# A change to a kernel

A Trainium2 kernel in raw Bass. Each change is traced through the code before it is run; then its result is given, and at the end why.

## The inputs

From the reference program:

~~~python
kernel_name = 'mk_gnn_resnorm_d2_gnn_r32_673f43'
_drawn_inputs = setup_inputs
def setup_inputs(seed: int=0):
    np.random.seed(seed)
    _w = jnp.asarray
    def _rec_inputs():
        import jax
        import jax.numpy as jnp
        _gk = jax.random.key(seed)
        x = 0.5001 + 0.2887 * jax.random.normal(jax.random.fold_in(_gk, 1), (3125, 128), jnp.float32)
        _s = jax.random.randint(jax.random.fold_in(_gk, 2), (50000,), 0, 3125, jnp.int32)
        _d = jax.random.randint(jax.random.fold_in(_gk, 3), (50000,), 0, 3125, jnp.int32)
        _loop = jnp.arange(3125, dtype=jnp.int32)
        src = jnp.concatenate([_s, _d, _loop])
        dst = jnp.concatenate([_d, _s, _loop])
        _o = jnp.argsort(dst, stable=True)
        src = src[_o]
        dst = dst[_o]
        edge_type_9 = jax.random.randint(jax.random.fold_in(_gk, 12), (103125,), 0, 9, jnp.int32)
        return (x, src, dst, edge_type_9)
    x, src, dst, edge_type_9 = _rec_inputs()
    def _L0_gnn_setup():
        import jax, jax.numpy as jnp
        import numpy as np
        N_NODES = 50000
        HIDDEN = 128
        N_REL = 9
        N_LAYERS = 3
        N_EDGES = 18750
        key = jax.random.key(seed)
        k1, k2, k3, k4, k5 = jax.random.split(key, 5)
        edge_index = jax.random.randint(k1, (2, N_EDGES), 0, N_NODES, dtype=jnp.int64 if jax.config.jax_enable_x64 else jnp.int32)
        edge_type = jax.random.randint(k2, (N_EDGES,), 0, N_REL, dtype=edge_index.dtype)
        embeddings = jax.random.uniform(k3, (N_NODES, HIDDEN), dtype=jnp.float32)
        weights = jax.random.uniform(k4, (N_LAYERS, N_REL, HIDDEN, HIDDEN), dtype=jnp.float32)
        biases = jax.random.uniform(k5, (N_LAYERS, N_REL, HIDDEN), dtype=jnp.float32)
        return {'edge_index': edge_index, 'edge_type': edge_type, 'embeddings': embeddings, 'weights': weights, 'biases': biases}
    _L0_gnn_all = _L0_gnn_setup()
    _L0_gnn_in = {k: v for k, v in _L0_gnn_all.items() if k in ('weights', 'biases')}
    del _L0_gnn_all
    def _L1_gnn_setup():
        import jax, jax.numpy as jnp
        import numpy as np
        N_NODES = 1250
        N_EDGES = 20000
        D_FEAT = 128
        key = jax.random.key(seed)
        k1, k2, k3, k4 = jax.random.split(key, 4)
        x = jax.random.normal(k1, (N_NODES, D_FEAT), dtype=jnp.float32)
        beta = jax.random.uniform(k2, (1,), dtype=jnp.float32)
        row = jax.random.randint(k3, (N_EDGES,), 0, N_NODES)
        col = (row + 1 + jax.random.randint(k4, (N_EDGES,), 0, N_NODES - 1)) % N_NODES
        edge_index = jnp.stack([row, col]).astype(jnp.int64)
        return {'x': x, 'beta': beta, 'edge_index': edge_index}
    _L1_gnn_all = _L1_gnn_setup()
    _L1_gnn_in = {k: v for k, v in _L1_gnn_all.items() if k in ('beta',)}
    del _L1_gnn_all
    return {'x': x, 'src': src, 'dst': dst, 'edge_type_9': edge_type_9, 'L0_gnn_weights': _L0_gnn_in['weights'], 'L0_gnn_biases': _L0_gnn_in['biases'], 'L1_gnn_beta': _L1_gnn_in['beta']}
def setup_inputs(seed=0):
    import zlib
    import numpy as np
    out = dict(_drawn_inputs(seed))
    spreads = {}
    factors = {}
    for name, (base, spread) in spreads.items():
        noise = np.random.default_rng([zlib.crc32(name.encode()), seed]).standard_normal(out[name].shape)
        drawn = base * np.exp(spread * noise) if base else spread * noise
        out[name] = jnp.asarray(drawn.astype(out[name].dtype))
    for name, factor in factors.items():
        out[name] = (out[name] * factor).astype(out[name].dtype)
    return out
~~~

## The kernel

This version passes the check below. Parts that the changes do not touch are left out, as marked.

~~~python
from contextlib import ExitStack
import concourse.bass as bass
from concourse import mybir
F32 = mybir.dt.float32
BF16 = mybir.dt.bfloat16
I32 = mybir.dt.int32
I16 = mybir.dt.int16
ALU = mybir.AluOpType
ACT = mybir.ActivationFunctionType
AX = mybir.AxisListType
P = 128
U = 8
HALF = 4
G = 2
RING = 24
BIG = 1.0e30
EPS = 1e-05
NO_ROW = 999
def gnn_program(nc, x, src, dst, edge_type, weights, biases, beta, out):
    N, D = x.shape
    E = src.shape[0]
    L, R = weights.shape[0], weights.shape[1]
    NB = -(-N // P)
    NP = NB * P
    LAST = N - (NB - 1) * P
    RF = R * D
    ET = -(-E // (P * U)) * U
    FULL = E // ET
    REST = E - FULL * ET
    assert D == P and FULL == P - 1 and G == 2
    NK = NB + 1
    PAD_ROW = NB * P
    GP = G * P
    NT = -(-(E + NB * (GP - 1)) // GP * G // U) * U
    NG = NT // G
    TW = NT + RING
    SLACK = P * ET - E
    assert (E + NB * (GP - 1)) // GP * G <= NT and NT + G * -(-SLACK // GP) <= TW
    SG = RING // G
    LEAD = NG % SG
    assert LEAD > 5 and RING % HALF == 0 and LEAD * G % HALF == 0
    PAYS = 4
    HL = 2 * D + 4
    G3 = 3 * D
    XC = RF // G3
    XB = 5
    XU = 5
    assert NB % XU == 0 and RF % G3 == 0
    table = nc.dram_tensor("sorted_edges", (P * TW, PAYS), I32, kind="Internal").ap()
    xt = nc.dram_tensor("x_of_type", (R * NP, D), F32, kind="Internal").ap()
    yt = nc.dram_tensor("attended_rows", (NP, HL), F32, kind="Internal").ap()
    with ExitStack() as ctx:
        def sb(name, shape, dt=F32):
            return ctx.enter_context(nc.sbuf_tensor(name, shape, dt))
        def sem(name):
            return ctx.enter_context(nc.semaphore(name))
        nodes = sb("nodes", [P, NB, D])
        wsb = sb("wsb", [P, L * R, D])
        bias = sb("bias", [P, L * RF])
        hT = sb("hT", [P, NP])
        ident = sb("ident", [P, P])
        identb = sb("identb", [P, P], BF16)
        zerob = sb("zerob", [P, 512], BF16)
        iota_r = sb("iota_r", [P, P])
        srt = sb("srt", [P, TW, PAYS], I32)
        rowf = sb("rowf", [P, TW])
        blk = sb("blk", [P, TW])
        blki = sb("blki", [P, TW], I32)
        betab = sb("betab", [P, 1])
        idx = sb("idx", [P, RING], I32)
        oh = sb("oh", [P, U, P])
        sm = sb("sm", [P, 12, NK])
        smi = sb("smi", [P, 2, NK], I32)
        REGION = 27 * 1024
        region = sb("region", [P, REGION])
        used = [0]
        def part(words, dt=F32):
            a = region[:, used[0]:used[0] + words]
            used[0] += words
            assert used[0] <= REGION, used[0]
            return a if dt == F32 else a.bitcast(dt)
# ... lines 82 to 88 left out
        tmp, tmpi = blk[:, 0:ET], blki[:, 0:ET]
        srci, dsti, typei = (hT[:, n * ET:(n + 1) * ET].bitcast(I32) for n in range(3))
        used[0] = 0
        grow = part(U * D).rearrange("p (u d) -> p u d", u=U)
# ... lines 93 to 95 left out
        gat = part(RING * HL).rearrange("p (u w) -> p u w", u=RING)
        rows = part(NB * HL).rearrange("p (b w) -> p b w", b=NB)
        acc = part(NB * (D + 1)).rearrange("p (b w) -> p b w", b=NB)
        gt = part(2 * GP).rearrange("p (s w) -> p s w", s=2)
        yb = part(2 * P).rearrange("p (s w) -> p s w", s=2)
        neg = part(GP, BF16).rearrange("p (s w) -> p s w", s=2)
        pr = part(2 * GP).rearrange("p (s w) -> p s w", s=2)
        pt = part(2 * GP).rearrange("p (s w) -> p s w", s=2)
        nmn = part(4)
        nold = part(4)
        scl = part(4)
        tmx = part(4)
        fin = part(NB * D).rearrange("p (b w) -> p b w", b=NB)
# ... lines 109 to 112 left out
        nm = sb("nm", [P, NB])
        ps = ctx.enter_context(nc.psum_tensor("ps", [P, 8, 512], F32))
        agg = ps[:, 0:7, :].rearrange("p k n -> p (k n)")
        s_edges = sem("s_edges")
        s_const = sem("s_const")
        s_pool = sem("s_pool")
        s_d = sem("s_d")
        s_a = sem("s_a")
# ... lines 121 to 129 left out
        s_idx = sem("s_idx")
        s_g = [sem(f"s_g{u}") for u in range(RING)]
# ... lines 132 to 134 left out
        s_tr = sem("s_tr")
        s_gt = sem("s_gt")
        s_ny = sem("s_ny")
        s_sc = sem("s_sc")
        s_mx = sem("s_mx")
        s_nm = sem("s_nm")
        s_no = sem("s_no")
        s_up = sem("s_up")
        s_ex = sem("s_ex")
        s_pt = sem("s_pt")
        s_pc = sem("s_pc")
        s_pv = sem("s_pv")
        s_ac = sem("s_ac")
        s_out = sem("s_out")
        marks = {}
        block = ctx.enter_context(nc.Block())
        def reg_wait(eng, s, value):
            eng.wait_ge(s, value)
            eng.nop(nofuse=True)
        @block.vector
        def _(dve):
            steps = [0]
            def step(ins, mark=None):
                steps[0] += 1
                ins.then_inc(s_d, 1)
                dve.wait_ge(s_d, steps[0])
                if mark:
                    marks[mark] = steps[0]
            dve.sem_inc(s_used, U)
            dve.sem_inc(s_pv, SG)
# ... lines 165 to 219 left out
            with dve.Fori(0, ET // U - 1) as i:
                for h in range(2):
# ... lines 222 to 224 left out
                    nc_.tensor_copy(sring[:, h * HALF:(h + 1) * HALF, :],
                                    pay[:, bass.ds(i * U + (U + h * HALF), HALF), :]).then_inc(s_sidx, 1)
            dve.wait_ge(s_pool, 8)
            step(nc_.memset(blk[:, :], 0.0))
            for b in range(NB - 1):
                step(nc_.scalar_tensor_tensor(out=blk[:, :], in0=rowf[:, :], scalar=te[:, b:b + 1],
                                              in1=blk[:, :], op0=ALU.is_ge, op1=ALU.add))
            step(nc_.tensor_copy(blki[:, :], blk[:, :]), "blocks")
            dve.wait_ge(s_srt, 16)
            step(nc_.tensor_copy(rowf[:, :], srt[:, :, 2]))
            def put_idx(word, lo, h):
                nc_.tensor_copy(idx[:, h * HALF:(h + 1) * HALF],
                                srt[:, bass.ds(lo, HALF), word]).then_inc(s_idx, 1)
# ... lines 238 to 281 left out
            def layer_norm(z, y):
                for b in range(NB):
                    ins = nc_.bn_stats(stats[:, b, :], z[:, b, :])
                step(ins)
                for b in range(NB):
                    ins = nc_.bn_aggr(mv[:, b, :], stats[:, b, :])
                step(ins)
                step(nc_.tensor_scalar(mv[:, :, 1], mv[:, :, 1], EPS, None, ALU.add), f"var{len(roots)}")
                roots.append(0)
                dve.wait_ge(s_a, len(roots))
                step(nc_.reciprocal(mv[:, :, 1], mv[:, :, 1]))
                for b in range(NB):
                    ins = nc_.tensor_scalar(y(b), z[:, b, :], mv[:, b, 0:1], mv[:, b, 1:2],
                                            ALU.subtract, ALU.mult)
                step(ins)
# ... lines 297 to 318 left out
            step(nc_.tensor_tensor(nm[:, :], ss, rt, ALU.mult))
            step(nc_.tensor_tensor(nm[:, :], nm[:, :], rt, ALU.mult))
            step(nc_.tensor_scalar(nm[:, :], nm[:, :], betab[:, 0:1], -1.0, ALU.mult, ALU.mult))
            step(nc_.tensor_copy(acc, rows[:, :, D:2 * D + 1]))
# ... lines 323 to 330 left out
            def attend_step(k, j, on):
                later = k is not j
                if 0 in on:
                    s = j % 2
                    b = dve.value_load(blki[0:1, bass.ds(k * G, 1)], min_val=0, max_val=NB - 1)
                    if later or j >= 2:
                        reg_wait(dve, s_sc, k - 1)
                    for t in range(G):
                        nc_.tensor_scalar(neg[:, s, t * P:(t + 1) * P], iota_r[:, :],
                                          rowf[:, bass.ds(k * G + t, 1)], -BIG,
                                          ALU.not_equal, ALU.mult).then_inc(s_ny, 1)
                    nc_.tensor_copy(yb[:, s, :], hT[:, bass.ds(b * P, P)]).then_inc(s_ny, 1)
                if 1 in on:
                    s = (j - 1) % 2
                    v = k - 1
                    b = dve.value_load(blki[0:1, bass.ds(v * G, 1)], min_val=0, max_val=NB - 1)
                    if later or j >= 3:
                        dve.wait_ge(s_ex, v * 2 - 2)
                    if later or j >= 2:
                        reg_wait(dve, s_up, v)
                    nc_.tensor_copy(nold[:, s:s + 1], nm[:, bass.ds(b, 1)]).then_inc(s_no, 1)
                    dve.wait_ge(s_sc, v + 1)
                    nc_.tensor_reduce(tmx[:, s:s + 1], ps[:, 2 + s, 0:GP], AX.X, ALU.max).then_inc(s_mx, 1)
                    dve.wait_ge(s_no, v + 1)
                    dve.wait_ge(s_mx, v + 1)
                    nc_.scalar_tensor_tensor(out=nmn[:, s:s + 1], in0=tmx[:, s:s + 1], scalar=-1.0,
                                             in1=nold[:, s:s + 1], op0=ALU.mult,
                                             op1=ALU.min).then_inc(s_nm, 1)
                    reg_wait(dve, s_nm, v + 1)
                    nc_.tensor_copy(nm[:, bass.ds(b, 1)], nmn[:, s:s + 1]).then_inc(s_up, 1)
                if 5 in on:
                    v = k - 5
                    b = dve.value_load(blki[0:1, bass.ds(v * G, 1)], min_val=0, max_val=NB - 1)
                    dve.wait_ge(s_pv, v + (SG + 1))
                    if later or j >= 6:
                        reg_wait(dve, s_ac, v)
                    a = acc.rearrange("p b w -> p (b w)")[:, bass.ds(b * (D + 1), D + 1)]
                    nc_.scalar_tensor_tensor(out=a, in0=a, scalar=scl[:, (j - 5) % 4:(j - 5) % 4 + 1],
                                             in1=ps[:, 6 + (j - 5) % 2, 0:D + 1],
                                             op0=ALU.mult, op1=ALU.add).then_inc(s_ac, 1)
                if 0 in on and j % 2 == 1:
                    q = j // 2 + 4
                    if later or q * HALF >= RING:
                        reg_wait(dve, s_tr, k + (2 * (4 - RING // HALF) + 1))
                    put_idx(1, k * G + (4 * HALF - G), q % (RING // HALF))
            for k in range(LEAD):
                attend_step(k, k, [t for t in (0, 1, 5) if k >= t])
            with dve.Fori(0, NG // SG) as i:
                for j in range(LEAD, LEAD + SG):
                    attend_step(i * SG + j, j, [0, 1, 5])
            for k in range(NG, NG + 5):
                attend_step(k, k - NG + LEAD + 2 * SG, [t for t in (1, 5) if k - t < NG])
            dve.wait_ge(s_ac, NG)
            den = sm[:, 11, 0:NB]
            step(nc_.reciprocal(den, acc[:, :, D]))
            for b in range(NB):
                ins = nc_.scalar_tensor_tensor(out=fin[:, b, :], in0=acc[:, b, 0:D], scalar=den[:, b:b + 1],
                                               in1=rows[:, b, D:2 * D], op0=ALU.mult, op1=ALU.add)
# ... lines 389 to 427 left out
        def _(pool):
# ... lines 429 to 432 left out
            nc_.iota(iota_r[:, :], pattern=[[1, P]], base=0, channel_multiplier=0,
                     allow_small_or_imprecise_dtypes=True).then_inc(s_pool, 1)
            nc_.iota(rowf[:, :], pattern=[[1, TW]], base=0, channel_multiplier=0,
                     allow_small_or_imprecise_dtypes=True).then_inc(s_pool, 1)
            pool.wait_ge(s_pool, 5)
            nc_.affine_select(out=ident[:, :], in_=ident[:, :], compare_op=ALU.not_equal, fill=1.0, base=0,
# ... lines 439 to 441 left out
            pool.wait_ge(s_pool, 7)
            nc_.tensor_copy(identb[:, :], ident[:, :]).then_inc(s_pool, 1)
            pool.wait_ge(s_fill, 16)
            with pool.Fori(0, ET // U) as i:
# ... lines 446 to 451 left out
            def gather(source, to, slot):
                pool.indirect_dma_start(
                    out=to[:, slot, :], out_offset=None, in_=source,
                    in_offset=bass.IndirectOffsetOnAxis(ap=idx[:, slot:slot + 1], axis=0),
                ).then_inc(s_g[slot], 16)
            for l in range(L):
                for u in range(XU):
                    pool.wait_ge(s_xd[u], 16 * (NB // XU) * (l + 1))
                with pool.Fori(0, NT // U) as i:
                    for u in range(U):
# ... lines 462 to 464 left out
                        gather(xt, grow, u)
            pool.wait_ge(s_yt, 16)
            Q0 = LEAD * G // HALF
            for q in range(Q0):
                pool.wait_ge(s_idx, L * (NT // HALF + 2) + q + 1)
                pool.wait_ge(s_pv, 2 * q + 2)
                for u in range(HALF):
                    gather(yt, gat, (q * HALF + u) % RING)
            with pool.Fori(0, NG // SG) as i:
                for q in range(Q0, Q0 + RING // HALF):
                    pool.wait_ge(s_idx, i * (RING // HALF) + (L * (NT // HALF + 2) + q + 1))
                    reg_wait(pool, s_pv, i * SG + (2 * q + 2))
# ... lines 477 to 479 left out
        def _(pe):
# ... lines 481 to 484 left out
            def turn(source):
                for b in range(NB):
                    mm = pe.transpose(ps[:, b // 4, (b % 4) * P:(b % 4 + 1) * P], source(b), ident[:, :])
                    if b % 4 == 3 or b == NB - 1:
                        mm.then_inc(s_t, 1)
# ... lines 490 to 492 left out
            for l in range(L):
# ... lines 494 to 507 left out
                with pe.Fori(0, NT // U) as i:
                    for u in range(U):
                        if u % G == 0:
                            b = pe.value_load(blki[0:1, bass.ds(i * U + u, 1)], min_val=0, max_val=NB - 1)
                        pe.wait_ge(s_g[u], i * 16 + 16 * (NT // U * l + 1))
                        pe.wait_ge(s_oh, i * U + (NT * l + u + 1))
                        pe.matmul(agg[:, bass.ds(b * P, P)], grow[:, u, :], oh[:, u, :], start=False,
                                  stop=False, skip_group_check=True).then_inc(s_used, 1)
            pe.wait_ge(s_d, marks["sums"])
            turn(lambda b: hT[:, b * P:(b + 1) * P])
# ... lines 518 to 520 left out
            def attend_step(k, j, on):
                later = k is not j
                if 0 in on:
                    for t in range(G):
                        slot, turns = (j * G + t) % RING, j * G // RING
                        base = 16 * (NT // U * L) if slot < U else 0
                        if later:
                            pe.wait_ge(s_g[slot], loop * 16 + (base + 16 * turns + 16))
                        else:
                            pe.wait_ge(s_g[slot], base + 16 * turns + 16)
                    if later or j >= 2:
                        pe.wait_ge(s_gt, k - 1)
                    for t in range(G):
                        mm = pe.transpose(ps[:, j % 2, t * P:(t + 1) * P], gat[:, (j * G + t) % RING, 0:D],
                                          ident[:, :])
                    mm.then_inc(s_tr, 1)
                if 1 in on:
                    v, s = k - 1, (j - 1) % 2
                    pe.wait_ge(s_gt, v + 1)
                    pe.wait_ge(s_ny, v * (G + 1) + (G + 1))
                    if later or j >= 3:
                        pe.wait_ge(s_ex, v * 2 - 2)
                    pe.matmul(ps[:, 2 + s, 0:GP], yb[:, s, :], gt[:, s, :], start=True, stop=False)
                    for t in range(G):
                        mm = pe.matmul(ps[:, 2 + s, t * P:(t + 1) * P], neg[:, s, t * P:(t + 1) * P],
                                       identb[:, :], start=False, stop=(t == G - 1))
                    mm.then_inc(s_sc, 1)
                if 3 in on:
                    v, s = k - 3, (j - 3) % 2
                    pe.wait_ge(s_ex, v * 2 + 1)
                    if later or j >= 5:
                        pe.wait_ge(s_pc, v - 1)
                    for t in range(G):
                        mm = pe.transpose(ps[:, 4 + s, t * P:(t + 1) * P], pr[:, s, t * P:(t + 1) * P],
                                          ident[:, :])
                    mm.then_inc(s_pt, 1)
                if 4 in on:
                    v, s = k - 4, (j - 4) % 2
                    pe.wait_ge(s_pc, v + 1)
                    if later or j >= 6:
                        pe.wait_ge(s_ac, v - 1)
                    for t in range(G):
                        mm = pe.matmul(ps[:, 6 + s, 0:D + 1], pt[:, s, t * P:(t + 1) * P],
                                       gat[:, ((j - 4) * G + t) % RING, D:2 * D + 1],
                                       start=(t == 0), stop=(t == G - 1))
                    mm.then_inc(s_pv, 1)
            for k in range(LEAD):
                attend_step(k, k, [t for t in (0, 1, 3, 4) if k >= t])
            with pe.Fori(0, NG // SG) as loop:
                for j in range(LEAD, LEAD + SG):
                    attend_step(loop * SG + j, j, [0, 1, 3, 4])
            for k in range(NG, NG + 4):
                attend_step(k, k - NG + LEAD + 2 * SG, [t for t in (1, 3, 4) if k - t < NG])
        @block.scalar
        def _(act):
# ... lines 576 to 586 left out
            def attend_step(k, j, on):
                later = k is not j
                if 0 in on:
                    s = j % 2
                    act.wait_ge(s_tr, k + 1)
                    if later or j >= 2:
                        act.wait_ge(s_sc, k - 1)
                    act.activation(gt[:, s, :], ps[:, s, 0:GP], ACT.Copy).then_inc(s_gt, 1)
                if 2 in on:
                    v, s = k - 2, (j - 2) % 2
                    act.wait_ge(s_nm, v + 1)
                    if later or j >= 4:
                        act.wait_ge(s_pt, v - 1)
                    act.activation(pr[:, s, :], ps[:, 2 + s, 0:GP], ACT.Exp,
                                   bias=nmn[:, s:s + 1]).then_inc(s_ex, 1)
                    if later or j >= 6:
                        act.wait_ge(s_ac, v - 3)
                    act.activation(scl[:, (j - 2) % 4:(j - 2) % 4 + 1], nold[:, s:s + 1], ACT.Exp,
                                   bias=nmn[:, s:s + 1], scale=-1.0).then_inc(s_ex, 1)
                if 3 in on:
                    v, s = k - 3, (j - 3) % 2
                    act.wait_ge(s_pt, v + 1)
                    if later or j >= 5:
                        act.wait_ge(s_pv, v + (SG - 1))
                    act.activation(pt[:, s, :], ps[:, 4 + s, 0:GP], ACT.Copy).then_inc(s_pc, 1)
            for k in range(LEAD):
                attend_step(k, k, [t for t in (0, 2, 3) if k >= t])
            with act.Fori(0, NG // SG) as i:
                for j in range(LEAD, LEAD + SG):
                    attend_step(i * SG + j, j, [0, 2, 3])
            for k in range(NG, NG + 3):
                attend_step(k, k - NG + LEAD + 2 * SG, [t for t in (2, 3) if k - t < NG])
            act.wait_ge(s_d, marks["var2"])
            act.activation(mv[:, :, 1], mv[:, :, 1], ACT.Sqrt).then_inc(s_a, 1)
_INS = ['x', 'src', 'dst', 'edge_type_9', 'L0_gnn_weights', 'L0_gnn_biases', 'L1_gnn_beta']
def kernel(**inputs):
# ... lines 623 to 628 left out
    for name in _INS:
        a = _np.ascontiguousarray(inputs[name])
        arrays[f"in_{name}_dram"] = a
        args.append(nc.dram_tensor(f"in_{name}_dram", a.shape, _mybir.dt.from_np(a.dtype), kind="ExternalInput").ap())
    n, d = inputs['x'].shape
    args.append(nc.dram_tensor("out_0_dram", (n, d), _mybir.dt.float32, kind="ExternalOutput").ap())
# ... lines 635 to 638 left out
~~~

## The check

Each version is built for the chip and then run in the instruction-level simulator with its race detector on. The run must end, and the outputs must be finite and agree with the reference within bounds. A version can fail by a data race, a semaphore race, a deadlock, NaN or inf, wrong values, a read of memory that it has not written, or a refusal by the build. The simulator fills memory that was never written with NaN and refuses most reads of bytes that still belong to an earlier tile.

## Change 1, to the kernel above

~~~diff
--- before.py
+++ after.py
@@ -36,9 +36,12 @@
     TW = NT + RING
     SLACK = P * ET - E
     assert (E + NB * (GP - 1)) // GP * G <= NT and NT + G * -(-SLACK // GP) <= TW
-    SG = RING // G
-    LEAD = NG % SG
-    assert LEAD > 5 and RING % HALF == 0 and LEAD * G % HALF == 0
+    SG = HALF // G
+    SR = RING // HALF
+    NS = NT // HALF
+    LEAD = NS % SR + SR
+    GP2 = SG * GP
+    assert SG == 2 and RING % HALF == 0 and NT % HALF == 0 and SR % 4 == 2 and LEAD % 2 == 0
     PAYS = 4
     HL = 2 * D + 4
     G3 = 3 * D
@@ -60,17 +63,24 @@
         hT = sb("hT", [P, NP])
         ident = sb("ident", [P, P])
         identb = sb("identb", [P, P], BF16)
+        maskb = sb("maskb", [P, P], BF16)
         zerob = sb("zerob", [P, 512], BF16)
         iota_r = sb("iota_r", [P, P])
         srt = sb("srt", [P, TW, PAYS], I32)
         rowf = sb("rowf", [P, TW])
         blk = sb("blk", [P, TW])
-        blki = sb("blki", [P, TW], I32)
+        iota_g = sb("iota_g", [P, NG])
+        fresh = sb("fresh", [P, NG])
+        hist = sb("hist", [P, NG + 1])
+        blkc = sb("blkc", [P, NG], I32)
+        blka = sb("blka", [P, NG], I32)
         betab = sb("betab", [P, 1])
         idx = sb("idx", [P, RING], I32)
         oh = sb("oh", [P, U, P])
         sm = sb("sm", [P, 12, NK])
         smi = sb("smi", [P, 2, NK], I32)
+        wide = sb("wide", [P, TW], I32)
+        nodes_i = wide[:, :]
         REGION = 27 * 1024
         region = sb("region", [P, REGION])
         used = [0]
@@ -86,7 +96,7 @@
         keyb = part(ET // 2, BF16)
         pos = part(ET)
         posi = part(ET, I32)
-        tmp, tmpi = blk[:, 0:ET], blki[:, 0:ET]
+        tmp, tmpi = blk[:, 0:ET], nodes_i[:, 0:ET]
         srci, dsti, typei = (hT[:, n * ET:(n + 1) * ET].bitcast(I32) for n in range(3))
         used[0] = 0
         grow = part(U * D).rearrange("p (u d) -> p u d", u=U)
@@ -96,21 +106,23 @@
         gat = part(RING * HL).rearrange("p (u w) -> p u w", u=RING)
         rows = part(NB * HL).rearrange("p (b w) -> p b w", b=NB)
         acc = part(NB * (D + 1)).rearrange("p (b w) -> p b w", b=NB)
-        gt = part(2 * GP).rearrange("p (s w) -> p s w", s=2)
-        yb = part(2 * P).rearrange("p (s w) -> p s w", s=2)
-        neg = part(GP, BF16).rearrange("p (s w) -> p s w", s=2)
-        pr = part(2 * GP).rearrange("p (s w) -> p s w", s=2)
-        pt = part(2 * GP).rearrange("p (s w) -> p s w", s=2)
-        nmn = part(4)
-        nold = part(4)
-        scl = part(4)
-        tmx = part(4)
+        gt = part(2 * GP2).rearrange("p (s w) -> p s w", s=2)
+        yb = part(2 * SG * P).rearrange("p (s w) -> p s w", s=2)
+        neg = part(GP2, BF16).rearrange("p (s w) -> p s w", s=2)
+        pr = part(2 * GP2).rearrange("p (s w) -> p s w", s=2)
+        pt = part(2 * GP2).rearrange("p (s w) -> p s w", s=2)
+        ntm = part(2 * SG).rearrange("p (s w) -> p s w", s=2)
+        old = part(2 * SG).rearrange("p (s w) -> p s w", s=2)
+        dif = part(2 * SG).rearrange("p (s w) -> p s w", s=2)
+        scl = part(4 * SG).rearrange("p (s w) -> p s w", s=4)
         fin = part(NB * D).rearrange("p (b w) -> p b w", b=NB)
         sq = part(D)
         ltri, ones = oh[:, 0, :], oh[:, 1, :]
         stats = sb("stats", [P, NB, 6])
         mv = sb("mv", [P, NB, 2])
-        nm = sb("nm", [P, NB])
+        selfm = sb("selfm", [P, NB])
+        lastm = sb("lastm", [P, NB])
+        fold = sb("fold", [P, 4, NB])
         ps = ctx.enter_context(nc.psum_tensor("ps", [P, 8, 512], F32))
         agg = ps[:, 0:7, :].rearrange("p k n -> p (k n)")
         s_edges = sem("s_edges")
@@ -136,11 +148,13 @@
         s_gt = sem("s_gt")
         s_ny = sem("s_ny")
         s_sc = sem("s_sc")
+        s_yb = sem("s_yb")
         s_mx = sem("s_mx")
         s_nm = sem("s_nm")
-        s_no = sem("s_no")
-        s_up = sem("s_up")
+        s_od = sem("s_od")
+        s_df = sem("s_df")
         s_ex = sem("s_ex")
+        s_sl = sem("s_sl")
         s_pt = sem("s_pt")
         s_pc = sem("s_pc")
         s_pv = sem("s_pv")
@@ -148,6 +162,9 @@
         s_out = sem("s_out")
         marks = {}
         block = ctx.enter_context(nc.Block())
+        def block_of(eng, offsets, k, most):
+            return nc.values_load_multi_w_load_instructions(
+                offsets[0:1, bass.ds(k * SG, SG)], engines=[eng.engine], min_val=0, max_val=most)[1]
         def reg_wait(eng, s, value):
             eng.wait_ge(s, value)
             eng.nop(nofuse=True)
@@ -161,7 +178,7 @@
                 if mark:
                     marks[mark] = steps[0]
             dve.sem_inc(s_used, U)
-            dve.sem_inc(s_pv, SG)
+            dve.sem_inc(s_pv, SR)
             dve.sem_inc(s_xe, XB)
             dve.sem_inc(s_xm, XU * XC)
             nc_ = dve
@@ -224,12 +241,19 @@
                     dve.nop(nofuse=True)
                     nc_.tensor_copy(sring[:, h * HALF:(h + 1) * HALF, :],
                                     pay[:, bass.ds(i * U + (U + h * HALF), HALF), :]).then_inc(s_sidx, 1)
-            dve.wait_ge(s_pool, 8)
-            step(nc_.memset(blk[:, :], 0.0))
+            dve.wait_ge(s_pool, 9)
+            bg = blk[:, 0:NG]
+            step(nc_.memset(bg, 0.0))
+            step(nc_.tensor_scalar(te, te, 1.0 / G, None, ALU.mult))
             for b in range(NB - 1):
-                step(nc_.scalar_tensor_tensor(out=blk[:, :], in0=rowf[:, :], scalar=te[:, b:b + 1],
-                                              in1=blk[:, :], op0=ALU.is_ge, op1=ALU.add))
-            step(nc_.tensor_copy(blki[:, :], blk[:, :]), "blocks")
+                step(nc_.scalar_tensor_tensor(out=bg, in0=iota_g[:, :], scalar=te[:, b:b + 1],
+                                              in1=bg, op0=ALU.is_ge, op1=ALU.add))
+            nc_.tensor_scalar(blkc[:, :], bg, float(P), None, ALU.mult)
+            nc_.tensor_scalar(blka[:, :], bg, float(D + 1), None, ALU.mult)
+            nc_.memset(hist[:, 0:1], BIG)
+            step(nc_.tensor_tensor(fresh[:, 1:NG], bg[:, 1:NG], bg[:, 0:NG - 1], ALU.not_equal))
+            nc_.memset(fresh[:, 0:1], BIG)
+            step(nc_.tensor_scalar(fresh[:, 1:NG], fresh[:, 1:NG], 2 * BIG, -BIG, ALU.mult, ALU.add))
             dve.wait_ge(s_srt, 16)
             step(nc_.tensor_copy(rowf[:, :], srt[:, :, 2]))
             def put_idx(word, lo, h):
@@ -288,7 +312,7 @@
                 step(ins)
                 step(nc_.tensor_scalar(mv[:, :, 1], mv[:, :, 1], EPS, None, ALU.add), f"var{len(roots)}")
                 roots.append(0)
-                dve.wait_ge(s_a, len(roots))
+                dve.wait_ge(s_a, 1 if len(roots) == 1 else 4)
                 step(nc_.reciprocal(mv[:, :, 1], mv[:, :, 1]))
                 for b in range(NB):
                     ins = nc_.tensor_scalar(y(b), z[:, b, :], mv[:, b, 0:1], mv[:, b, 1:2],
@@ -316,10 +340,10 @@
             for b in range(NB):
                 ins = nc_.tensor_scalar(rows[:, b, 0:D], rows[:, b, D:2 * D], rt[:, b:b + 1], None, ALU.mult)
             step(ins, "rows")
-            step(nc_.tensor_tensor(nm[:, :], ss, rt, ALU.mult))
-            step(nc_.tensor_tensor(nm[:, :], nm[:, :], rt, ALU.mult))
-            step(nc_.tensor_scalar(nm[:, :], nm[:, :], betab[:, 0:1], -1.0, ALU.mult, ALU.mult))
-            step(nc_.tensor_copy(acc, rows[:, :, D:2 * D + 1]))
+            step(nc_.tensor_tensor(selfm[:, :], ss, rt, ALU.mult))
+            step(nc_.tensor_tensor(selfm[:, :], selfm[:, :], rt, ALU.mult))
+            step(nc_.tensor_scalar(selfm[:, :], selfm[:, :], betab[:, 0:1], -1.0, ALU.mult, ALU.mult))
+            step(nc_.memset(acc, 0.0))
             for b in range(0, NB, 4):
                 n = min(4, NB - b)
                 dve.wait_ge(s_t, T0 + 7 + b // 4 + 1)
@@ -329,63 +353,84 @@
             for q in range(4):
                 put_idx(1, q * HALF, q)
             def attend_step(k, j, on):
+                s = j % 2
                 later = k is not j
                 if 0 in on:
-                    s = j % 2
-                    b = dve.value_load(blki[0:1, bass.ds(k * G, 1)], min_val=0, max_val=NB - 1)
                     if later or j >= 2:
-                        reg_wait(dve, s_sc, k - 1)
-                    for t in range(G):
-                        nc_.tensor_scalar(neg[:, s, t * P:(t + 1) * P], iota_r[:, :],
-                                          rowf[:, bass.ds(k * G + t, 1)], -BIG,
-                                          ALU.not_equal, ALU.mult).then_inc(s_ny, 1)
-                    nc_.tensor_copy(yb[:, s, :], hT[:, bass.ds(b * P, P)]).then_inc(s_ny, 1)
-                if 1 in on:
-                    s = (j - 1) % 2
-                    v = k - 1
-                    b = dve.value_load(blki[0:1, bass.ds(v * G, 1)], min_val=0, max_val=NB - 1)
-                    if later or j >= 3:
-                        dve.wait_ge(s_ex, v * 2 - 2)
+                        dve.wait_ge(s_sc, k - 1)
+                    nc_.tensor_tensor(
+                        neg[:, s, :].rearrange("p (t r) -> p t r", t=HALF),
+                        iota_r[:, :].unsqueeze(1).to_broadcast([P, HALF, P]),
+                        rowf[:, bass.ds(k * HALF, HALF)].unsqueeze(2).to_broadcast([P, HALF, P]),
+                        ALU.not_equal).then_inc(s_ny, 1)
+                if 4 in on:
+                    v = k - 4
+                    dve.wait_ge(s_sl, v + 1)
+                    dve.wait_ge(s_pv, v + (SR + 1))
+                    bs = block_of(dve, blka, v, (NB - 1) * (D + 1))
+                    for g in range(SG):
+                        if g or later or j >= 5:
+                            reg_wait(dve, s_ac, v * SG + g)
+                        a = acc.rearrange("p b w -> p (b w)")[:, bass.ds(bs[g], D + 1)]
+                        nc_.scalar_tensor_tensor(out=a, in0=a, scalar=scl[:, j % 4, g:g + 1],
+                                                 in1=ps[:, 6 + s, g * GP:g * GP + D + 1],
+                                                 op0=ALU.mult, op1=ALU.add).then_inc(s_ac, 1)
+                if 0 in on:
+                    dve.wait_ge(s_sc, k + 1)
+                    nc_.tensor_reduce(ntm[:, s, :], ps[:, 2 + s, :].rearrange("p (g e) -> p g e", g=SG),
+                                      AX.X, ALU.max, negate=True).then_inc(s_mx, 1)
+                    reg_wait(dve, s_mx, k + 1)
+                    new = hist[:, bass.ds(k * SG + 1, SG)]
+                    was = hist[:, bass.ds(k * SG, 1)]
+                    nc_.tensor_tensor_scan(new, fresh[:, bass.ds(k * SG, SG)], ntm[:, s, :], was,
+                                           ALU.max, ALU.min).then_inc(s_nm, 1)
+                    reg_wait(dve, s_nm, k + 1)
+                    nc_.tensor_tensor(old[:, s, :], hist[:, bass.ds(k * SG, SG)],
+                                      fresh[:, bass.ds(k * SG, SG)], ALU.max).then_inc(s_od, 1)
                     if later or j >= 2:
-                        reg_wait(dve, s_up, v)
-                    nc_.tensor_copy(nold[:, s:s + 1], nm[:, bass.ds(b, 1)]).then_inc(s_no, 1)
-                    dve.wait_ge(s_sc, v + 1)
-                    nc_.tensor_reduce(tmx[:, s:s + 1], ps[:, 2 + s, 0:GP], AX.X, ALU.max).then_inc(s_mx, 1)
-                    dve.wait_ge(s_no, v + 1)
-                    dve.wait_ge(s_mx, v + 1)
-                    nc_.scalar_tensor_tensor(out=nmn[:, s:s + 1], in0=tmx[:, s:s + 1], scalar=-1.0,
-                                             in1=nold[:, s:s + 1], op0=ALU.mult,
-                                             op1=ALU.min).then_inc(s_nm, 1)
-                    reg_wait(dve, s_nm, v + 1)
-                    nc_.tensor_copy(nm[:, bass.ds(b, 1)], nmn[:, s:s + 1]).then_inc(s_up, 1)
-                if 5 in on:
-                    v = k - 5
-                    b = dve.value_load(blki[0:1, bass.ds(v * G, 1)], min_val=0, max_val=NB - 1)
-                    dve.wait_ge(s_pv, v + (SG + 1))
-                    if later or j >= 6:
-                        reg_wait(dve, s_ac, v)
-                    a = acc.rearrange("p b w -> p (b w)")[:, bass.ds(b * (D + 1), D + 1)]
-                    nc_.scalar_tensor_tensor(out=a, in0=a, scalar=scl[:, (j - 5) % 4:(j - 5) % 4 + 1],
-                                             in1=ps[:, 6 + (j - 5) % 2, 0:D + 1],
-                                             op0=ALU.mult, op1=ALU.add).then_inc(s_ac, 1)
-                if 0 in on and j % 2 == 1:
-                    q = j // 2 + 4
-                    if later or q * HALF >= RING:
-                        reg_wait(dve, s_tr, k + (2 * (4 - RING // HALF) + 1))
-                    put_idx(1, k * G + (4 * HALF - G), q % (RING // HALF))
+                        dve.wait_ge(s_sl, k - 1)
+                    reg_wait(dve, s_od, k + 1)
+                    nc_.tensor_tensor(dif[:, s, :], new, old[:, s, :], ALU.subtract).then_inc(s_df, 1)
+                    if later or j >= 2:
+                        reg_wait(dve, s_tr, k - 1)
+                    put_idx(1, k * HALF + 4 * HALF, (j + 4) % SR)
             for k in range(LEAD):
-                attend_step(k, k, [t for t in (0, 1, 5) if k >= t])
-            with dve.Fori(0, NG // SG) as i:
-                for j in range(LEAD, LEAD + SG):
-                    attend_step(i * SG + j, j, [0, 1, 5])
-            for k in range(NG, NG + 5):
-                attend_step(k, k - NG + LEAD + 2 * SG, [t for t in (1, 5) if k - t < NG])
-            dve.wait_ge(s_ac, NG)
-            den = sm[:, 11, 0:NB]
-            step(nc_.reciprocal(den, acc[:, :, D]))
+                attend_step(k, k, [t for t in (0, 4) if k >= t])
+            with dve.Fori(0, (NS - LEAD) // SR) as i:
+                for j in range(LEAD, LEAD + SR):
+                    attend_step(i * SR + j, j, [0, 4])
+            for k in range(NS, NS + 4):
+                attend_step(k, k - NS + LEAD + 2 * SR, [4])
+            te, til = sm[:, 6, 0:NB], sm[:, 5, 0:NB]
+            step(nc_.tensor_scalar(te, te, -1.0, None, ALU.add))
+            step(nc_.memset(te[:, NB - 1:NB], float(NG - 1)))
+            step(nc_.memset(lastm[:, :], 0.0))
             for b in range(NB):
-                ins = nc_.scalar_tensor_tensor(out=fin[:, b, :], in0=acc[:, b, 0:D], scalar=den[:, b:b + 1],
-                                               in1=rows[:, b, D:2 * D], op0=ALU.mult, op1=ALU.add)
+                step(nc_.scalar_tensor_tensor(out=fin[:, 0:4, :].rearrange("p b w -> p (b w)")[:, 0:NG],
+                                              in0=iota_g[:, :], scalar=te[:, b:b + 1],
+                                              in1=hist[:, 1:NG + 1], op0=ALU.is_equal, op1=ALU.mult,
+                                              accum_out=lastm[:, b:b + 1]))
+            step(nc_.memset(til[:, NB - 1:NB], 1.0))
+            step(nc_.tensor_scalar(til, til, 0.0, None, ALU.is_equal))
+            step(nc_.tensor_scalar(til, til, 2 * BIG, -BIG, ALU.mult, ALU.add))
+            step(nc_.tensor_tensor(lastm[:, :], lastm[:, :], til, ALU.max))
+            both, w_acc, w_self, den = (fold[:, n, :] for n in range(4))
+            step(nc_.tensor_tensor(both, lastm[:, :], selfm[:, :], ALU.min))
+            step(nc_.tensor_tensor(w_acc, both, lastm[:, :], ALU.subtract))
+            step(nc_.tensor_tensor(w_self, both, selfm[:, :], ALU.subtract), "weights")
+            dve.wait_ge(s_a, 3)
+            step(nc_.tensor_tensor(den, acc[:, :, D], w_acc, ALU.mult))
+            step(nc_.tensor_tensor(den, den, w_self, ALU.add))
+            step(nc_.reciprocal(den, den))
+            step(nc_.tensor_tensor(w_acc, w_acc, den, ALU.mult))
+            step(nc_.tensor_tensor(w_self, w_self, den, ALU.mult))
+            step(nc_.tensor_scalar(w_self, w_self, 1.0, None, ALU.add))
+            for b in range(NB):
+                ins = nc_.tensor_scalar(fin[:, b, :], rows[:, b, D:2 * D], w_self[:, b:b + 1], None, ALU.mult)
+            step(ins)
+            for b in range(NB):
+                ins = nc_.scalar_tensor_tensor(out=fin[:, b, :], in0=acc[:, b, 0:D], scalar=w_acc[:, b:b + 1],
+                                               in1=fin[:, b, :], op0=ALU.mult, op1=ALU.add)
             step(ins)
             roots.append(0)
             layer_norm(fin, lambda b: fin[:, b, :])
@@ -432,7 +477,7 @@
             nc_.memset(ones, 1.0).then_inc(s_pool, 1)
             nc_.iota(iota_r[:, :], pattern=[[1, P]], base=0, channel_multiplier=0,
                      allow_small_or_imprecise_dtypes=True).then_inc(s_pool, 1)
-            nc_.iota(rowf[:, :], pattern=[[1, TW]], base=0, channel_multiplier=0,
+            nc_.iota(iota_g[:, :], pattern=[[1, NG]], base=0, channel_multiplier=0,
                      allow_small_or_imprecise_dtypes=True).then_inc(s_pool, 1)
             pool.wait_ge(s_pool, 5)
             nc_.affine_select(out=ident[:, :], in_=ident[:, :], compare_op=ALU.not_equal, fill=1.0, base=0,
@@ -441,6 +486,7 @@
                               pattern=[[1, P]], channel_multiplier=-1).then_inc(s_pool, 1)
             pool.wait_ge(s_pool, 7)
             nc_.tensor_copy(identb[:, :], ident[:, :]).then_inc(s_pool, 1)
+            nc_.tensor_scalar(maskb[:, :], ident[:, :], -BIG, None, ALU.mult).then_inc(s_pool, 1)
             pool.wait_ge(s_fill, 16)
             with pool.Fori(0, ET // U) as i:
                 for u in range(U):
@@ -464,16 +510,15 @@
                             reg_wait(pool, s_used, i * U + (NT * l + u + HALF))
                         gather(xt, grow, u)
             pool.wait_ge(s_yt, 16)
-            Q0 = LEAD * G // HALF
-            for q in range(Q0):
+            for q in range(LEAD):
                 pool.wait_ge(s_idx, L * (NT // HALF + 2) + q + 1)
-                pool.wait_ge(s_pv, 2 * q + 2)
+                pool.wait_ge(s_pv, q + 1)
                 for u in range(HALF):
                     gather(yt, gat, (q * HALF + u) % RING)
-            with pool.Fori(0, NG // SG) as i:
-                for q in range(Q0, Q0 + RING // HALF):
-                    pool.wait_ge(s_idx, i * (RING // HALF) + (L * (NT // HALF + 2) + q + 1))
-                    reg_wait(pool, s_pv, i * SG + (2 * q + 2))
+            with pool.Fori(0, (NS - LEAD) // SR) as i:
+                for q in range(LEAD, LEAD + SR):
+                    pool.wait_ge(s_idx, i * SR + (L * (NT // HALF + 2) + q + 1))
+                    reg_wait(pool, s_pv, i * SR + (q + 1))
                     for u in range(HALF):
                         gather(yt, gat, (q * HALF + u) % RING)
         @block.tensor
@@ -507,11 +552,11 @@
                               skip_group_check=True)
                 with pe.Fori(0, NT // U) as i:
                     for u in range(U):
-                        if u % G == 0:
-                            b = pe.value_load(blki[0:1, bass.ds(i * U + u, 1)], min_val=0, max_val=NB - 1)
+                        if u % HALF == 0:
+                            bs = block_of(pe, blkc, i * (U // HALF) + u // HALF, (NB - 1) * P)
                         pe.wait_ge(s_g[u], i * 16 + 16 * (NT // U * l + 1))
                         pe.wait_ge(s_oh, i * U + (NT * l + u + 1))
-                        pe.matmul(agg[:, bass.ds(b * P, P)], grow[:, u, :], oh[:, u, :], start=False,
+                        pe.matmul(agg[:, bass.ds(bs[u % HALF // G], P)], grow[:, u, :], oh[:, u, :], start=False,
                                   stop=False, skip_group_check=True).then_inc(s_used, 1)
             pe.wait_ge(s_d, marks["sums"])
             turn(lambda b: hT[:, b * P:(b + 1) * P])
@@ -519,58 +564,60 @@
             turn(lambda b: rows[:, b, 0:D])
             pe.wait_ge(s_d, marks["turned"])
             def attend_step(k, j, on):
+                s = j % 2
                 later = k is not j
                 if 0 in on:
-                    for t in range(G):
-                        slot, turns = (j * G + t) % RING, j * G // RING
-                        base = 16 * (NT // U * L) if slot < U else 0
-                        if later:
-                            pe.wait_ge(s_g[slot], loop * 16 + (base + 16 * turns + 16))
-                        else:
-                            pe.wait_ge(s_g[slot], base + 16 * turns + 16)
+                    for t in range(HALF):
+                        slot, turns = (j * HALF + t) % RING, j // SR
+                        landed = 16 * (NT // U * L if slot < U else 0) + 16 * turns + 16
+                        pe.wait_ge(s_g[slot], loop * 16 + landed if later else landed)
                     if later or j >= 2:
                         pe.wait_ge(s_gt, k - 1)
-                    for t in range(G):
-                        mm = pe.transpose(ps[:, j % 2, t * P:(t + 1) * P], gat[:, (j * G + t) % RING, 0:D],
+                    for t in range(HALF):
+                        mm = pe.transpose(ps[:, s, t * P:(t + 1) * P], gat[:, (j * HALF + t) % RING, 0:D],
                                           ident[:, :])
                     mm.then_inc(s_tr, 1)
-                if 1 in on:
-                    v, s = k - 1, (j - 1) % 2
-                    pe.wait_ge(s_gt, v + 1)
-                    pe.wait_ge(s_ny, v * (G + 1) + (G + 1))
-                    if later or j >= 3:
-                        pe.wait_ge(s_ex, v * 2 - 2)
-                    pe.matmul(ps[:, 2 + s, 0:GP], yb[:, s, :], gt[:, s, :], start=True, stop=False)
-                    for t in range(G):
-                        mm = pe.matmul(ps[:, 2 + s, t * P:(t + 1) * P], neg[:, s, t * P:(t + 1) * P],
-                                       identb[:, :], start=False, stop=(t == G - 1))
-                    mm.then_inc(s_sc, 1)
-                if 3 in on:
-                    v, s = k - 3, (j - 3) % 2
-                    pe.wait_ge(s_ex, v * 2 + 1)
-                    if later or j >= 5:
+                if 2 in on:
+                    v = k - 2
+                    pe.wait_ge(s_ex, v + 1)
+                    if later or j >= 4:
                         pe.wait_ge(s_pc, v - 1)
-                    for t in range(G):
+                    for t in range(HALF):
                         mm = pe.transpose(ps[:, 4 + s, t * P:(t + 1) * P], pr[:, s, t * P:(t + 1) * P],
                                           ident[:, :])
                     mm.then_inc(s_pt, 1)
-                if 4 in on:
-                    v, s = k - 4, (j - 4) % 2
+                if 3 in on:
+                    v = k - 3
                     pe.wait_ge(s_pc, v + 1)
-                    if later or j >= 6:
-                        pe.wait_ge(s_ac, v - 1)
-                    for t in range(G):
-                        mm = pe.matmul(ps[:, 6 + s, 0:D + 1], pt[:, s, t * P:(t + 1) * P],
-                                       gat[:, ((j - 4) * G + t) % RING, D:2 * D + 1],
-                                       start=(t == 0), stop=(t == G - 1))
+                    if later or j >= 5:
+                        pe.wait_ge(s_ac, v * SG - SG)
+                    for t in range(HALF):
+                        g = t // G
+                        mm = pe.matmul(ps[:, 7 - s, g * GP:g * GP + D + 1],
+                                       pt[:, 1 - s, t * P:(t + 1) * P],
+                                       gat[:, ((j - 3) * HALF + t) % RING, D:2 * D + 1],
+                                       start=(t % G == 0), stop=(t % G == G - 1))
                     mm.then_inc(s_pv, 1)
+                if 0 in on:
+                    pe.wait_ge(s_gt, k + 1)
+                    pe.wait_ge(s_yb, k + 1)
+                    pe.wait_ge(s_ny, k + 1)
+                    if later or j >= 2:
+                        pe.wait_ge(s_ex, k - 1)
+                    for g in range(SG):
+                        pe.matmul(ps[:, 2 + s, g * GP:(g + 1) * GP], yb[:, s, g * P:(g + 1) * P],
+                                  gt[:, s, g * GP:(g + 1) * GP], start=True, stop=False)
+                        for t in range(g * G, (g + 1) * G):
+                            mm = pe.matmul(ps[:, 2 + s, t * P:(t + 1) * P], neg[:, s, t * P:(t + 1) * P],
+                                           maskb[:, :], start=False, stop=(t % G == G - 1))
+                    mm.then_inc(s_sc, 1)
             for k in range(LEAD):
-                attend_step(k, k, [t for t in (0, 1, 3, 4) if k >= t])
-            with pe.Fori(0, NG // SG) as loop:
-                for j in range(LEAD, LEAD + SG):
-                    attend_step(loop * SG + j, j, [0, 1, 3, 4])
-            for k in range(NG, NG + 4):
-                attend_step(k, k - NG + LEAD + 2 * SG, [t for t in (1, 3, 4) if k - t < NG])
+                attend_step(k, k, [t for t in (0, 2, 3) if k >= t])
+            with pe.Fori(0, (NS - LEAD) // SR) as loop:
+                for j in range(LEAD, LEAD + SR):
+                    attend_step(loop * SR + j, j, [0, 2, 3])
+            for k in range(NS, NS + 3):
+                attend_step(k, k - NS + LEAD + 2 * SR, [t for t in (2, 3) if k - t < NS])
         @block.scalar
         def _(act):
             for l in range(L):
@@ -585,37 +632,46 @@
             act.activation(sm[:, 10, 0:NB], sm[:, 9, 0:NB], ACT.Sqrt).then_inc(s_a, 1)
             act.wait_ge(s_d, marks["turned"])
             def attend_step(k, j, on):
+                s = j % 2
                 later = k is not j
                 if 0 in on:
-                    s = j % 2
+                    bs = block_of(act, blkc, k, (NB - 1) * P)
+                    if later or j >= 2:
+                        reg_wait(act, s_sc, k - 1)
+                    for g in range(SG):
+                        ins = act.copy(yb[:, s, g * P:(g + 1) * P], hT[:, bass.ds(bs[g], P)])
+                    ins.then_inc(s_yb, 1)
                     act.wait_ge(s_tr, k + 1)
-                    if later or j >= 2:
-                        act.wait_ge(s_sc, k - 1)
-                    act.activation(gt[:, s, :], ps[:, s, 0:GP], ACT.Copy).then_inc(s_gt, 1)
+                    act.activation(gt[:, s, :], ps[:, s, :], ACT.Copy).then_inc(s_gt, 1)
                 if 2 in on:
-                    v, s = k - 2, (j - 2) % 2
-                    act.wait_ge(s_nm, v + 1)
+                    v = k - 2
+                    act.wait_ge(s_pt, v + 1)
                     if later or j >= 4:
+                        act.wait_ge(s_pv, v + (SR - 1))
+                    act.activation(pt[:, s, :], ps[:, 4 + s, :], ACT.Copy).then_inc(s_pc, 1)
+                if 1 in on:
+                    v = k - 1
+                    if later or j >= 3:
                         act.wait_ge(s_pt, v - 1)
-                    act.activation(pr[:, s, :], ps[:, 2 + s, 0:GP], ACT.Exp,
-                                   bias=nmn[:, s:s + 1]).then_inc(s_ex, 1)
-                    if later or j >= 6:
-                        act.wait_ge(s_ac, v - 3)
-                    act.activation(scl[:, (j - 2) % 4:(j - 2) % 4 + 1], nold[:, s:s + 1], ACT.Exp,
-                                   bias=nmn[:, s:s + 1], scale=-1.0).then_inc(s_ex, 1)
-                if 3 in on:
-                    v, s = k - 3, (j - 3) % 2
-                    act.wait_ge(s_pt, v + 1)
+                    reg_wait(act, s_nm, v + 1)
+                    for g in range(SG):
+                        ins = act.activation(pr[:, 1 - s, g * GP:(g + 1) * GP],
+                                             ps[:, 3 - s, g * GP:(g + 1) * GP], ACT.Exp,
+                                             bias=hist[:, bass.ds(v * SG + (g + 1), 1)])
+                    ins.then_inc(s_ex, 1)
                     if later or j >= 5:
-                        act.wait_ge(s_pv, v + (SG - 1))
-                    act.activation(pt[:, s, :], ps[:, 4 + s, 0:GP], ACT.Copy).then_inc(s_pc, 1)
+                        act.wait_ge(s_ac, v * SG - 3 * SG)
+                    act.wait_ge(s_df, v + 1)
+                    act.activation(scl[:, (j - 1) % 4, :], dif[:, 1 - s, :], ACT.Exp).then_inc(s_sl, 1)
             for k in range(LEAD):
-                attend_step(k, k, [t for t in (0, 2, 3) if k >= t])
-            with act.Fori(0, NG // SG) as i:
-                for j in range(LEAD, LEAD + SG):
-                    attend_step(i * SG + j, j, [0, 2, 3])
-            for k in range(NG, NG + 3):
-                attend_step(k, k - NG + LEAD + 2 * SG, [t for t in (2, 3) if k - t < NG])
+                attend_step(k, k, [t for t in (0, 1, 2) if k >= t])
+            with act.Fori(0, (NS - LEAD) // SR) as i:
+                for j in range(LEAD, LEAD + SR):
+                    attend_step(i * SR + j, j, [0, 1, 2])
+            for k in range(NS, NS + 2):
+                attend_step(k, k - NS + LEAD + 2 * SR, [t for t in (1, 2) if k - t < NS])
+            act.wait_ge(s_d, marks["weights"])
+            act.activation(fold[:, 1:3, :], fold[:, 1:3, :], ACT.Exp).then_inc(s_a, 1)
             act.wait_ge(s_d, marks["var2"])
             act.activation(mv[:, :, 1], mv[:, :, 1], ACT.Sqrt).then_inc(s_a, 1)
 _INS = ['x', 'src', 'dst', 'edge_type_9', 'L0_gnn_weights', 'L0_gnn_biases', 'L1_gnn_beta']
~~~

### Trace

**Step 1. Inventory, in the diff's order.**
- Constants: SG becomes 2 groups per step. SR=6 steps per ring, NS steps, LEAD and GP2 are new.
- SBUF: `maskb`, `iota_g`, `fresh`, `hist`, `blkc`, `blka` and `wide` are added, and `blki` goes. `tmpi` moves to `wide`.
- Region: `gt`, `yb`, `neg`, `pr`, `pt` double. `ntm`, `old`, `dif` and a 4-slot `scl` replace `nmn`, `nold`, `tmx`.
- `selfm`, `lastm`, `fold` replace `nm`. Semaphores `s_yb`, `s_od`, `s_df`, `s_sl` are added; `s_no` and `s_up` go.
- VectorE: block offsets, fresh flags, the attention steps with a scan, `put_idx` each step, and a weighted fold at the end.
- GpSimd: `iota_g`, `maskb`, and gather loops in steps of 4 tiles.
- TensorE: block loads per pair, stages 0, 2, 3, PSUM banks 0 to 7 by parity.
- ScalarE: `yb` copies, wider copies and Exp, `scl` from `dif`, and one more Exp on `fold`.

**Step 2. Numbers.** N=3125 gives NB=25, and E=103125. E+25*255=109500, which needs 428 groups, so NT=856, NG=428, TW=880. NS=214, SR=6, LEAD=214%6+6=10. The loop runs (214-10)/6=34 trips with j=10..15. The assertion holds: 6%4=2, LEAD even, 856%4=0.

**Step 3. Space.** Do the new buffers fit? The visible tensors sum to about 197 KB before and about 206.6 KB after, against about 212,800 bytes usable, though some allocations may be left out. The region's visible parts come to about 24433 of 27648 words, and lines 93 to 95 are left out, so this total cannot be closed. No failure is shown.

**Step 4. Preparation.** `maskb` makes the ninth `s_pool` increment, and VectorE waits for 9 before its `s_d` steps, which TensorE waits on through `marks["turned"]`. `hist[:, 0:1]` and `fresh[:, 0:1]` are written before use, and later steps on the VectorE queue wait after them. `fresh` becomes BIG at a new block and -BIG elsewhere. The scan gives min(max(fresh, state), ntm), the running negative maximum, restarted per block. `old` then is BIG at a new block, so `dif` is -BIG and Exp gives 0. The arithmetic is sound.

**Step 5. Two-slot buffers.** Parity holds over a trip because SR is even.
- `yb`, `gt`, `neg`: reused after `s_sc >= k - 1`, which is step k-2's scores.
- Banks 2 and 3: TensorE waits `s_ex >= k - 1`; that Exp followed `s_nm`, which followed the reduce.
- `pr` waits `s_pt >= v - 1`, `pt` waits `s_pv >= v + (SR - 1)` with 6 pre-added, banks 4/5 wait `s_pc`, and banks 6/7 wait `s_ac >= v * SG - SG`.
- `dif`: VectorE waits `s_sl >= k - 1`, so step k-2's Exp has read its slot.

All of these close.

**Step 6. Ring of 24.** `put_idx(1, k * HALF + 4 * HALF, (j + 4) % SR)` replaces the indices of step k-2 after `s_tr >= k - 1`. Its last read is columns 868..871, under 880. GpSimd waits `s_pv >= q + 1`, meaning step q-6 has been consumed. The six-slot index agrees over trips because 6 is the trip length.

**Step 7. Does a cycle appear?** VectorE at k needs pv of k-4, which TensorE issues in step k-1 before its score. That needs the ScalarE copy in step k-2, which needs the transpose in TensorE's step k-2. ScalarE's scl for v needs `s_ac` through v-4, done by VectorE at step v. No cycle is found.

**Step 8. The four-slot `scl`.** Write: `scl[:, (j - 1) % 4, :]` for v=k-1. Read: `scl[:, j % 4, g:g + 1]` for v=k-4. Inside one trip the reader's j is the writer's plus 3, so both name one slot. Does this hold across a trip, with SR=6, not a multiple of 4?
- k=13 (i=0, j=13): v=12 is written to slot 0. v=12 is read at k=16, which is i=1, j=10: slot 2. The slots differ.
- k=14: v=13 goes to slot 1; its read at k=17 (j=11) is slot 3.
- k=15: v=14 goes to slot 2; its read at k=18 (j=12) is slot 0.

The old 12-step trip was a multiple of 4. `SR % 4 == 2` guarantees the mismatch at every trip boundary: a shift by 2.

**Step 9. Is the wrong slot also unordered?** Slot 2 receives v=14 from ScalarE at k=15. Its waits are `s_ac >= 14*2 - 6 = 22`, so accumulation through v=10, and `s_df >= 15`. VectorE's read of slot 2 at k=16 serves v=12 and raises `s_ac` to 25 and 26, so the writer does not wait for it.

Does the reader wait for the write? The write is the 15th `s_sl`. At k=16 VectorE waits `s_sl >= 13`; at k=15 it waited `s_sl >= 14`. Through `s_pv >= 12 + 7`, TensorE had waited `s_pc >= 13` and `s_ex >= 14`. Through `s_sc >= 16`, it had waited `s_gt >= 16`, `s_yb >= 16` and `s_ex >= 14`. In ScalarE's step 15, `yb` and `gt` precede stage 1, whose `scl` write is last. Nothing orders the two accesses. The engines run in parallel and synchronize only by semaphores, as the Trainium skill's architecture page says, so this is a real race on `scl` slot 2.

**Step 10. Values besides.** Reads of v=13 and v=14 at the boundary find slots 3 and 0 with v=11 and v=12. Later writers of those slots wait `s_ac >= 28` and `s_ac >= 30`, so those are ordered but stale. A zero scale at a new block would be lost or misplaced, so sums would also be wrong. The tail starts at j=22, slot 2, and repeats the shift.

**Step 11. The end.** `fold` waits: `s_a` counts 1 for var, 2 for the root, 3 for Exp, 4 for the last Sqrt, and the waits match. `lastm` selects `hist` at a block's last group; parts of `te` and `til` are left out, so their values are not settled.

**Step 12. Weighing.** The build seems likely to accept the kernel, and the lead steps 0..15 agree on slots. The first fault is met at the second trip, k=16: VectorE's `scl` read for v=12 against ScalarE's write for v=14, ordered by no wait. Wrong scale factors follow on every schedule, but only in the outputs, after the race would be reported. The forecast is a data race, with wrong values as the second choice.

Verdict before the run: it fails with a data race (chance of passing: 4 in 100).

### Result

The version failed with a data race.

~~~text
RaceCondition: Single-core race (core 0)
READ(region) without proper synchronization with prior op WRITE(region) which is Activation instruction #184, but this READ is only synchronized with Activation instructions through #180.
Prior Instruction I-5656 : ACT Activation wait:S[s_df]>=R[Activation_tmp_5433] out=[dt.float32@region_set+20077:[[27648, 128], [1, 2]]] in=[dt.float32@region_set+20069:[[27648, 128], [1, 2]], 0, 1, 0] func=ActivationFunctionType.Exp  update:S[s_sl]++1
Current Instruction I-1744 : DVE TensorScalarPtr out=[dt.float32@region_set:R[DVE_tmp_1742][[27648, 128], [1, 129]]] in=[dt.float32@region_set:R[DVE_tmp_1742][[27648, 128], [1, 129]], dt.float32@region_set+20077:[[27648, 128], [1, 1]], dt.float32@ps_set+3072:[[4096, 128], [1, 129]]] op0=AluOpType.mult reverse0=False op1=AluOpType.add reverse1=False apply_transpose=False is_tensor_scalar_addr=False is_scalar_tensor_tensor=True is_tensor_tensor_scan=False negate_second_output=False  update:S[s_ac]++1
~~~

## Trying a fix

Steps 8 and 9 found this fault. The prior write, `region_set+20077` from `region_set+20069`, is `scl` slot 2 for v=14. The current DVE read serves v=12 from bank 6, offset 3072. ACT #184 lies beyond the synchronized #180. Six slots, `SR`, match the trip.

~~~diff
--- before.py
+++ after.py
@@ -115,5 +115,5 @@
         old = part(2 * SG).rearrange("p (s w) -> p s w", s=2)
         dif = part(2 * SG).rearrange("p (s w) -> p s w", s=2)
-        scl = part(4 * SG).rearrange("p (s w) -> p s w", s=4)
+        scl = part(SR * SG).rearrange("p (s w) -> p s w", s=SR)
         fin = part(NB * D).rearrange("p (b w) -> p b w", b=NB)
         sq = part(D)
@@ -373,5 +373,5 @@
                             reg_wait(dve, s_ac, v * SG + g)
                         a = acc.rearrange("p b w -> p (b w)")[:, bass.ds(bs[g], D + 1)]
-                        nc_.scalar_tensor_tensor(out=a, in0=a, scalar=scl[:, j % 4, g:g + 1],
+                        nc_.scalar_tensor_tensor(out=a, in0=a, scalar=scl[:, (j - 4) % SR, g:g + 1],
                                                  in1=ps[:, 6 + s, g * GP:g * GP + D + 1],
                                                  op0=ALU.mult, op1=ALU.add).then_inc(s_ac, 1)
@@ -663,5 +663,5 @@
                         act.wait_ge(s_ac, v * SG - 3 * SG)
                     act.wait_ge(s_df, v + 1)
-                    act.activation(scl[:, (j - 1) % 4, :], dif[:, 1 - s, :], ACT.Exp).then_inc(s_sl, 1)
+                    act.activation(scl[:, (j - 1) % SR, :], dif[:, 1 - s, :], ACT.Exp).then_inc(s_sl, 1)
             for k in range(LEAD):
                 attend_step(k, k, [t for t in (0, 1, 2) if k >= t])
~~~

With six slots, v=12 is written and read in slot 0, and the tail's j=22 agrees with k=214 modulo 6. The `s_sl` wait orders each read, and the `s_ac` wait covers more than slot reuse needs. Four more words put the end of `sq` near 23413 of 27648. The remaining risk is a hidden value fault in the final fold, whose use of `te` and `til` rests partly on left-out lines. Chance of passing: 84 in 100.

The patched version passed the check.

The pass confirms that six slots end the reported race and that the outputs agree with the reference; the patched version was not run on a chip. The patch cures the fault: each read now finds its own step's factor, and nothing of the change is given up. The kept `s_ac` wait asks for the accumulation through v-4, where six slots need v-6. By the printed lines, the assertion `SR % 4 == 2` could be relaxed to an even `SR` of at least 4: the parity slots need the even number, and the kept `s_ac` wait needs at least four `scl` slots.

## Why change 1 failed

A slot chosen by a counter that restarts each trip names the same slot on both sides of the boundary where the slot count divides the trip length. The old trip of 12 steps, a multiple of 4, protected these lines. The fault would reach a chip too, since by the code wrong slots are read on every schedule, and engines order only by semaphores (the Trainium skill's architecture page).

The trace in hindsight. Steps 8 and 9 decided it and hold: first the slot shift, then the missing order.

Two labels slip. Step 1 lists `LEAD` as new, though it existed and was redefined. Step 12 calls steps 0..15 lead steps, though the lead is 0..9 and 10..15 are the first trip.

Step 3 left the region open because of omitted lines. The message puts `dif` at 20069, which is the printed sum without `grow`'s 1024 words. So an offset reset likely lies in the left-out part, and the space fits, since the program was built and ran.

Step 10's second fault, v = 13 and v = 14 reading slots 3 and 0, is real by the code, but the failing version stopped before a comparison; the patched version lacks it. Step 11 left `te` and `til` unsettled. The patched version keeps those lines, and its outputs agree with the reference.

To carry over. When a loop's trip length changes, check each buffer that is indexed by the in-trip counter modulo n and whose contents are carried over a trip boundary: either n divides the new trip length, or the writer's and the reader's indices must be made to agree there in another way. Walk writer and reader across one trip boundary.
